# A change to a kernel

A Trainium2 kernel in raw Bass. Each change is traced through the code before it is run; then its result is given, and at the end why.

## The inputs

From the reference program:

~~~python
kernel_name = 'mk_rec_standalone_d1_rec_r8_1de338'
_drawn_inputs = setup_inputs
def setup_inputs(seed: int=0):
    np.random.seed(seed)
    _w = jnp.asarray
    def _rec_inputs():
        import jax
        import jax.numpy as jnp
        _rk = jax.random.key(seed)
        r_hist_items = -0.000161372 + 0.999968 * jax.random.normal(jax.random.fold_in(_rk, 1), (2048, 200, 128), jnp.float32)
        r_hist_mask = jax.random.bernoulli(jax.random.fold_in(_rk, 2), 0.5013, (2048, 200))
        r_hist_age_hours = jax.random.uniform(jax.random.fold_in(_rk, 3), (2048, 200), jnp.float32, 0.0, 168)
        r_hist_popularity = jax.random.uniform(jax.random.fold_in(_rk, 4), (2048, 200), jnp.float32, 0.0, 0.999999)
        return (r_hist_items, r_hist_mask, r_hist_age_hours, r_hist_popularity)
    r_hist_items, r_hist_mask, r_hist_age_hours, r_hist_popularity = _rec_inputs()
    def _L0_rec_setup():
        import jax, jax.numpy as jnp
        import numpy as np
        B, T, D = (512, 200, 128)
        K_SHORT = 5
        key = jax.random.key(seed)
        ks = jax.random.split(key, 8)
        hist_items = jax.random.normal(ks[0], (B, T, D), dtype=jnp.float32)
        hist_mask = jax.random.randint(ks[1], (B, T), 0, 2).astype(bool)
        hist_mask = hist_mask.at[:, 0].set(True)
        hist_age_hours = jax.random.uniform(ks[2], (B, T), dtype=jnp.float32) * 168.0
        hist_popularity = jax.random.uniform(ks[3], (B, T), dtype=jnp.float32)
        s = 1.0 / float(np.sqrt(D))
        Wq = jax.random.normal(ks[4], (D, D), dtype=jnp.float32) * s
        Wk = jax.random.normal(ks[5], (D, D), dtype=jnp.float32) * s
        Wv = jax.random.normal(ks[6], (D, D), dtype=jnp.float32) * s
        gate_w = jax.random.normal(ks[7], (1, 2), dtype=jnp.float32) * 0.5
        gate_b = jnp.zeros((1,), dtype=jnp.float32)
        ln_gamma = jnp.ones((D,), dtype=jnp.float32)
        ln_beta = jnp.zeros((D,), dtype=jnp.float32)
        decay_alpha = jnp.asarray(0.05, dtype=jnp.float32)
        return {'hist_items': hist_items, 'hist_mask': hist_mask, 'hist_age_hours': hist_age_hours, 'hist_popularity': hist_popularity, 'Wq': Wq, 'Wk': Wk, 'Wv': Wv, 'gate_w': gate_w, 'gate_b': gate_b, 'ln_gamma': ln_gamma, 'ln_beta': ln_beta, 'decay_alpha': decay_alpha}
    _L0_rec_all = _L0_rec_setup()
    _L0_rec_in = {k: v for k, v in _L0_rec_all.items() if k in ('Wq', 'Wk', 'Wv', 'gate_w', 'gate_b', 'ln_gamma', 'ln_beta', 'decay_alpha')}
    del _L0_rec_all
    return {'r_hist_items': r_hist_items, 'r_hist_mask': r_hist_mask, 'r_hist_age_hours': r_hist_age_hours, 'r_hist_popularity': r_hist_popularity, 'L0_rec_Wq': _L0_rec_in['Wq'], 'L0_rec_Wk': _L0_rec_in['Wk'], 'L0_rec_Wv': _L0_rec_in['Wv'], 'L0_rec_gate_w': _L0_rec_in['gate_w'], 'L0_rec_gate_b': _L0_rec_in['gate_b'], 'L0_rec_ln_gamma': _L0_rec_in['ln_gamma'], 'L0_rec_ln_beta': _L0_rec_in['ln_beta'], 'L0_rec_decay_alpha': _L0_rec_in['decay_alpha']}
def setup_inputs(seed=0):
    import zlib
    import numpy as np
    out = dict(_drawn_inputs(seed))
    spreads = {'L0_rec_ln_gamma': (1.0, 0.2), 'L0_rec_ln_beta': (0.0, 0.1)}
    factors = {'r_hist_popularity': 64.0, 'L0_rec_gate_w': 8.0}
    for name, (base, spread) in spreads.items():
        noise = np.random.default_rng([zlib.crc32(name.encode()), seed]).standard_normal(out[name].shape)
        drawn = base * np.exp(spread * noise) if base else spread * noise
        out[name] = jnp.asarray(drawn.astype(out[name].dtype))
    for name, factor in factors.items():
        out[name] = (out[name] * factor).astype(out[name].dtype)
    return out
~~~

## The kernel

This version passes the check below. Parts that the changes do not touch are left out, as marked.

~~~python
from contextlib import ExitStack
import concourse.bass as bass
from concourse import mybir
F32 = mybir.dt.float32
BF16 = mybir.dt.bfloat16
I32 = mybir.dt.int32
U8 = mybir.dt.uint8
ALU = mybir.AluOpType
ACT = mybir.ActivationFunctionType
AX_X = mybir.AxisListType.X
P = 128
USERS_PER_CHUNK = 16
CHUNKS = 4
PAIR = 2
STRIP = P // CHUNKS
GROUP = USERS_PER_CHUNK * CHUNKS
BLOCKS = P // USERS_PER_CHUNK
WINDOW = 5
X_SLOTS = 3
UNROLL = 6
TILE_RING = UNROLL // 2
FIRST_LOOP, LOOPS = 5, 4
MASKED = -1.0e30
HALVES = 2
SV = 13
SV_HALF = (SV + 1) // 2
class Step:
    def __init__(self, const, it=None, stride=UNROLL):
        self.const, self.it, self.stride = const, it, stride
# ... lines 30 to 33 left out
    def per(self, n):
        return Step(self.const // n, self.it, self.stride // n)
    def times(self, factor, plus=0):
        if self.it is None:
            return factor * self.const + plus
        return self.it * (factor * self.stride) + (factor * self.const + plus)
    def inside(self, first, end):
        return self.it is not None or first <= self.const < end
def wait(eng, sem, value):
    if not isinstance(value, int) or value > 0:
        eng.wait_ge(sem, value)
def hold(eng, sem, value, held):
    wait(eng, sem, value)
    eng.sem_inc(held, 1)
def run_steps(eng, step, first, last):
    for i in range(first, FIRST_LOOP):
        step(Step(i))
    with eng.Fori(0, LOOPS) as it:
        for u in range(UNROLL):
            step(Step(FIRST_LOOP + u, it))
    for i in range(FIRST_LOOP + UNROLL * LOOPS, last + 1):
        step(Step(i))
def build(nc, items, mask, age, popularity, Wq, Wk, Wv, gate_w, gate_b, ln_gamma, ln_beta, decay_alpha, out):
    USERS, T, D = items.shape
    J = T // BLOCKS
    HALF = [0, (J + 1) // 2, J]
    GROUPS = USERS // GROUP
    TILES = USERS // P
    SP_ = J - SV
    SCALE = 1.0 / float(D) ** 0.5
# ... lines 64 to 71 left out
    with ctx:
        def sb(name, shape, dt=F32):
            return ctx.enter_context(nc.sbuf_tensor(name, shape, dt))
        def ps(name):
            return ctx.enter_context(nc.psum_tensor(name, [P, 512], F32))
        def sem(name):
            return ctx.enter_context(nc.semaphore(name))
# ... lines 79 to 81 left out
        attn_w = sb("attn_w", [P, CHUNKS, J, USERS_PER_CHUNK])
# ... lines 83 to 91 left out
        exp_sums = sb("exp_sums", [P, CHUNKS])
        sums_sb = sb("sums_sb", [P, D])
        mean_t = sb("mean_t", [P, PAIR * USERS_PER_CHUNK, BLOCKS])
        inv_den = sb("inv_den", [P, 1])
        attended = sb("attended", [P, D])
        attended_t = sb("attended_t", [P, P])
        age_n = sb("age_n", [P, T])
        pop_n = sb("pop_n", [P, T])
# ... lines 100 to 116 left out
        result = sb("result", [P, D])
        ident = sb("ident", [P, P])
        own = sb("own", [P, USERS_PER_CHUNK])
        pick = sb("pick", [P, CHUNKS, USERS_PER_CHUNK])
        pick2 = sb("pick2", [P, PAIR, USERS_PER_CHUNK])
        times_i = maskf[:, :].bitcast(I32)
        times = sb("times", [P, T])
        base_i = sb("base_i", [P, 1], I32)
# ... lines 125 to 136 left out
        attn_ps = ps("attn_ps")
        turn_ps = ps("turn_ps")
        max_ps = ps("max_ps")
        val_ps = ps("val_ps")
        mean_t_ps = turn_ps[:, 0:PAIR * USERS_PER_CHUNK]
        max_t_ps = max_ps[0:CHUNKS, 0:P]
        max_p_ps = max_ps[:, P:P + CHUNKS]
        attended_t_ps = val_ps[:, 0:P]
        long_ps = val_ps[:, P:P + D]
        x_loaded = [[sem(f"x_loaded{s}_{n}") for n in range(2 * HALVES)] for s in range(X_SLOTS)]
        x_free = sem("x_free")
        users_loaded = sem("users_loaded")
        consts_loaded = sem("consts_loaded")
        consts_built = sem("consts_built")
# ... lines 151 to 153 left out
        psum_cleared = sem("psum_cleared")
# ... lines 155 to 172 left out
        shifted = sem("shifted")
        exps_ready = sem("exps_ready")
        attn_w_ready = sem("attn_w_ready")
        exp_sums_ready = sem("exp_sums_ready")
        attn_sums_ready = sem("attn_sums_ready")
        inv_den_ready = sem("inv_den_ready")
        attended_ready = sem("attended_ready")
        attended_turned = sem("attended_turned")
# ... lines 181 to 193 left out
        row_idx_ready = sem("row_idx_ready")
# ... lines 195 to 200 left out
        row_base_moved = sem("row_base_moved")
        window_loaded = sem("window_loaded")
        short_sums = sem("short_sums")
# ... lines 204 to 208 left out
        held = {e: sem(f"held_{e}") for e in ("sync", "gpsimd", "vector")}
# ... lines 210 to 214 left out
        def _(sp):
            def load_users(k):
                hold(sp, ctx_sums, k.times(2), held["sync"])
                hold(sp, age_exp_ready, k.times(1), held["sync"])
                at = k.times(1)
                sp.dma_start(mask_n[:, :], mask_t[at]).then_inc(users_loaded, 16)
                sp.dma_start(age_n[:, :], age_t[at]).then_inc(users_loaded, 16)
                sp.dma_start(pop_n[:, :], pop_t[at]).then_inc(users_loaded, 16)
            def load_rows(g, h):
                for q in range(HALVES):
                    hold(sp, x_free, g.times(1, 1 - X_SLOTS), held["sync"])
                    sp.dma_start(x[g.const % X_SLOTS][:, PAIR * h:PAIR * (h + 1), HALF[q]:HALF[q + 1], :]
                                 .rearrange("p c j d -> p c (j d)"),
                                 items_g[g.times(1)][:, PAIR * h:PAIR * (h + 1), HALF[q] * D:HALF[q + 1] * D])\
                      .then_inc(x_loaded[g.const % X_SLOTS][HALVES * h + q], 16)
            def spread_logs(k):
                hold(sp, logs_summed, k.times(1, 1), held["sync"])
# ... lines 232 to 238 left out
            def step(i):
                if i.const % 2 == 0 and i.inside(-2, GROUPS - 2):
                    load_users((i + 2).per(2))
                if i.inside(0, GROUPS):
                    load_rows(i, 0)
                    load_rows(i, 1)
                if i.const % 2 == 0 and i.inside(-2, GROUPS - 2):
                    spread_logs((i + 2).per(2))
            run_steps(sp, step, -2, GROUPS - 1)
        @block.gpsimd
        def _(pool):
            nc.gpsimd.memset(ident[:, :], 0.0).then_inc(consts_built, 1)
            nc.gpsimd.memset(pick[:, :, :], 0.0).then_inc(consts_built, 1)
            nc.gpsimd.memset(own[:, :], 1.0).then_inc(consts_built, 1)
            nc.gpsimd.memset(ones8[:, :], 1.0).then_inc(consts_built, 1)
            nc.gpsimd.memset(tiny[:, 0:1], 1e-12).then_inc(consts_built, 1)
            nc.gpsimd.memset(tiny[:, 1:2], 1e-5).then_inc(consts_built, 1)
            nc.gpsimd.iota(times_i, [[1, T]], base=0, channel_multiplier=0).then_inc(consts_built, 1)
            nc.gpsimd.iota(base_i[:, :], [[0, 1]], base=0, channel_multiplier=T).then_inc(consts_built, 1)
            nc.gpsimd.memset(pick2[:, :, :], 0.0).then_inc(consts_built, 1)
            pool.wait_ge(consts_built, 9)
            nc.gpsimd.affine_select(out=ident[:, :], in_=ident[:, :], compare_op=ALU.not_equal, fill=1.0, base=0,
                                    pattern=[[-1, P]], channel_multiplier=1).then_inc(consts_built, 1)
            nc.gpsimd.affine_select(out=pick[:, :, :], in_=pick[:, :, :], compare_op=ALU.not_equal, fill=1.0, base=0,
                                    pattern=[[-STRIP, CHUNKS], [-1, USERS_PER_CHUNK]], channel_multiplier=1)\
                .then_inc(consts_built, 1)
            nc.gpsimd.affine_select(out=own[:, :], in_=own[:, :], compare_op=ALU.is_ge, fill=0.0, base=0,
                                    pattern=[[-BLOCKS, USERS_PER_CHUNK]], channel_multiplier=1).then_inc(consts_built, 1)
            nc.gpsimd.affine_select(out=pick2[:, :, :], in_=pick2[:, :, :], compare_op=ALU.not_equal, fill=1.0, base=0,
                                    pattern=[[-2 * STRIP, PAIR], [-1, USERS_PER_CHUNK]], channel_multiplier=1)\
                .then_inc(consts_built, 1)
            pool.wait_ge(consts_built, 13)
            nc.gpsimd.affine_select(out=pick2[:, :, :], in_=pick2[:, :, :], compare_op=ALU.not_equal, fill=1.0,
                                    base=-STRIP, pattern=[[-2 * STRIP, PAIR], [-1, USERS_PER_CHUNK]],
                                    channel_multiplier=1).then_inc(consts_built, 1)
            nc.gpsimd.affine_select(out=own[:, :], in_=own[:, :], compare_op=ALU.is_ge, fill=0.0, base=BLOCKS - 1,
                                    pattern=[[BLOCKS, USERS_PER_CHUNK]], channel_multiplier=-1)\
                .then_inc(consts_built, 1)
            pool.wait_ge(weights_ps, 2)
            def multiply(g, c):
                wait(pool, query_copied, g.times(2, c // PAIR + 1))
                wait(pool, scored_a, g.times(CHUNKS, c + 1 - 2))
                nc.gpsimd.tensor_tensor(products[c % 2][:, :, :], x[g.const % X_SLOTS][:, c, SV:J, :],
                                        query_sb[c // PAIR][:, c % PAIR:c % PAIR + 1, :].to_broadcast([P, SP_, D]), ALU.mult)\
                    .then_inc(products_ready, 1)
# ... lines 284 to 293 left out
            def sum_logs(k):
                wait(pool, log_ready, k.times(1, 1))
                wait(pool, penalty_ready, k.times(1, 1))
                nc.gpsimd.tensor_tensor(logs_n[:, :, 0:J], decay[:, :].rearrange("p (t j) -> p t j", t=BLOCKS),
                                        logs_n[:, :, 0:J], ALU.add)\
                    .then_inc(logs_summed, 1)
            def fetch_windows(k):
                wait(pool, row_idx_ready, k.times(1, 1))
                hold(pool, short_sums, k.times(WINDOW + 1), held["gpsimd"])
                for w in range(WINDOW):
                    nc.gpsimd.indirect_dma_start(
                        out=window[:, w, :], out_offset=None, in_=rows[:, :],
                        in_offset=bass.IndirectOffsetOnAxis(ap=row_idx[k.const % TILE_RING][:, 0:1], axis=0),
                        element_offset=w * D).then_inc(window_loaded, 16)
            def step(i):
                odd = i.const % 2 == 1
                if (i - 1).inside(0, GROUPS):
                    multiply(i - 1, 2)
                if not odd and i.inside(-2, GROUPS - 2):
                    sum_logs((i + 2).per(2))
                if (i - 1).inside(0, GROUPS):
                    multiply(i - 1, 3)
                if odd and i.inside(3, GROUPS + 3):
                    fetch_windows((i - 3).per(2))
                if i.inside(0, GROUPS):
                    multiply(i, 0)
                    multiply(i, 1)
                if odd and i.inside(-3, GROUPS - 3):
                    mask_decay((i + 3).per(2))
            run_steps(pool, step, -3, GROUPS + 2)
        @block.scalar
        def _(act):
            nc.scalar.preload_act_table_set("natural_log_exp_and_others")
# ... lines 327 to 334 left out
            act.wait_ge(alpha_v, 2)
            nc.scalar.activation(alpha[:, 3:4], alpha[:, 2:3], ACT.Exp, scale=-1.0).then_inc(alpha_a, 1)
            act.wait_ge(alpha_a, 1)
            nc.scalar.activation(alpha[:, 4:5], alpha[:, 3:4], ACT.Ln, bias=1.0).then_inc(alpha_a, 1)
            act.wait_ge(alpha_v, 5)
            act.wait_ge(consts_built, 9)
            def exp_age(k):
                wait(act, users_loaded, k.times(48, 48))
                wait(act, logs_summed, k.times(1))
                nc.scalar.activation(decay[:, :], age_n[:, :], ACT.Exp, scale=alpha[:, 7:8]).then_inc(age_exp_ready, 1)
            def log_decay(k):
                wait(act, decay_ready, k.times(1, 1))
                nc.scalar.activation(decay[:, :], decay[:, :], ACT.Ln, bias=tiny[:, 0:1]).then_inc(log_ready, 1)
            def exp_gate(k):
                wait(act, gate_chain, k.times(5, 5))
                nc.scalar.activation(ez, abs_z, ACT.Exp, scale=-1.0).then_inc(gate_exp, 1)
            def sum_products(g, c, first, end):
                if first == 0:
                    wait(act, products_ready, g.times(CHUNKS, c + 1))
                for j in range(first, end):
                    ins = nc.scalar.activation(products[c % 2][:, j, :], products[c % 2][:, j, :], ACT.Copy,
                                               accum_out=raw[g.const % 2][:, c, SV + j:SV + j + 1])
                if end == SP_:
                    ins.then_inc(scored_a, 1)
            def exponentials(g):
                wait(act, shifted, g.times(1, 1))
                wait(act, exp_sums_ready, g.times(1))
                wait(act, attn_w_ready, g.times(1))
                nc.scalar.activation(exps[:, :, :], logits[:, :, :], ACT.Exp).then_inc(exps_ready, 1)
            def copy_attended(g):
                wait(act, inv_den_ready, g.times(1, 1))
                wait(act, attended_turned, g.times(1))
                nc.scalar.activation(attended[:, :], attn_ps[:, 0:D], ACT.Copy, scale=inv_den[:, 0:1])\
                    .then_inc(attended_ready, 1)
            def copy_attended_t(k):
                wait(act, attended_turned, k.times(2, 2))
                wait(act, long_ready, k.times(1))
                nc.scalar.activation(attended_t[:, :], attended_t_ps, ACT.Copy).then_inc(attended_copied, 1)
            def copy_sums(g, h):
                wait(act, sums_ready, g.times(2, h + 1))
                wait(act, mean_turned, g.times(2, h))
                nc.scalar.activation(sums_sb[:, :], sums_ps[h][:, 0:D], ACT.Copy).then_inc(sums_copied, 1)
            def copy_mean(g, h):
                wait(act, mean_turned, g.times(2, h + 1))
                wait(act, query_ready, g.times(2, h))
                nc.scalar.activation(mean_t[:, :, :], mean_t_ps.rearrange("p (b t) -> p b t", t=1)
                                     .to_broadcast([P, PAIR * USERS_PER_CHUNK, BLOCKS]), ACT.Copy)\
                    .then_inc(mean_copied, 1)
            def copy_query(g, h):
                wait(act, products_ready, g.times(CHUNKS, PAIR * (h + 1) - CHUNKS))
                wait(act, query_ready, g.times(2, h + 1))
                nc.scalar.activation(query_sb[h][:, :, :].rearrange("p c d -> p (c d)"), query_ps[h][:, 0:PAIR * D],
                                     ACT.Copy).then_inc(query_copied, 1)
            def inverse_deviation(k):
                wait(act, stats_ready, k.times(2, 2))
                nc.scalar.activation(ln_var, mean_var1, ACT.Ln, bias=tiny[:, 1:2]).then_inc(ln_var_ready, 1)
                wait(act, ln_var_ready, k.times(1, 1))
                nc.scalar.activation(rstd, ln_var, ACT.Exp, scale=-0.5).then_inc(rstd_ready, 1)
            def store(k):
                wait(act, result_ready, k.times(1, 1))
                act.dma_start(out_t[k.times(1)], result[:, :]).then_inc(stored, 16)
            def step(i):
                odd = i.const % 2 == 1
                load, behind = i.inside(0, GROUPS), (i - 1).inside(0, GROUPS)
                logs, kl = not odd and i.inside(-2, GROUPS - 2), (i + 2).per(2)
                gates, kg = odd and i.inside(-1, GROUPS - 1), (i + 1).per(2)
                finish, kf = not odd and i.inside(4, GROUPS + 4), (i - 4).per(2)
                if odd and i.inside(5, GROUPS + 5):
                    store((i - 5).per(2))
                if logs:
                    log_decay(kl)
                if behind:
                    sum_products(i - 1, 1, 0, 5)
                if load:
                    copy_sums(i, 0)
                if behind:
                    sum_products(i - 1, 1, 5, 10)
                if load:
                    copy_mean(i, 0)
                if behind:
                    sum_products(i - 1, 1, 10, SP_)
                    sum_products(i - 1, 2, 0, 3)
                if load:
                    copy_query(i, 0)
                if behind:
                    sum_products(i - 1, 2, 3, SP_)
                if behind:
                    sum_products(i - 1, 3, 0, SP_)
                if finish:
                    inverse_deviation(kf)
                if (i - 2).inside(0, GROUPS):
                    copy_attended(i - 2)
                if gates:
                    exp_gate(kg)
                if load:
                    copy_sums(i, 1)
                    sum_products(i, 0, 0, 5)
                    copy_mean(i, 1)
                    sum_products(i, 0, 5, 10)
                if odd and i.inside(3, GROUPS + 3):
                    copy_attended_t((i - 3).per(2))
                if load:
                    copy_query(i, 1)
                if behind:
                    exponentials(i - 1)
                if load:
                    sum_products(i, 0, 10, SP_)
                if odd and i.inside(-3, GROUPS - 3):
                    exp_age((i + 3).per(2))
            run_steps(act, step, -3, GROUPS + 3)
            act.wait_ge(stored, 16 * TILES)
        @block.tensor
        def _(pe):
            pe.wait_ge(consts_loaded, 16 * 8)
            pe.wait_ge(consts_built, 14)
            pe.matmul(max_ps[:, 0:D], wq_sb, wk_sb, start=True, stop=True).then_inc(weights_ps, 1)
            pe.transpose(val_ps[:, 0:D], wv_sb, ident[:, :]).then_inc(weights_ps, 1)
            pe.wait_ge(weights_ready, 2)
            pe.wait_ge(psum_cleared, 4)
            def masked_sums(g, h, q):
                if q == 0:
# ... lines 456 to 465 left out
                if q == HALVES - 1:
                    mm.then_inc(sums_ready, 1)
            def turn_sums(g, h):
                wait(pe, sums_copied, g.times(2, h + 1))
                pe.matmul(mean_t_ps, sums_sb[:, :], pick2[:, :, :].rearrange("p c b -> p (c b)"),
                          start=True, stop=True).then_inc(mean_turned, 1)
            def queries(g, h):
                wait(pe, mean_copied, g.times(2, h + 1))
                wait(pe, scored_v, g.times(2 * CHUNKS, 2 * (PAIR * (h + 1) - CHUNKS)))
                for c in range(PAIR):
                    users = mean_t[:, USERS_PER_CHUNK * c:USERS_PER_CHUNK * (c + 1), :]
                    mm = pe.matmul(query_ps[h][:, D * c:D * (c + 1)], users.rearrange("p b t -> p (b t)"),
                                   qk[:, :], start=True, stop=True)
                mm.then_inc(query_ready, 1)
            def turn_maxes(g):
                wait(pe, maxes_ready, g.times(1, 1))
                pe.transpose(max_t_ps, maxes[:, :], ident[:, :]).then_inc(maxes_turned, 1)
            def spread_gmax(g):
                wait(pe, gmax_ready, g.times(2, 2))
                pe.matmul(max_p_ps, gmax_wide[:, :, :].rearrange("c b t -> c (b t)"),
                          ident[0:CHUNKS, 0:CHUNKS], start=True, stop=True).then_inc(gmax_spread, 1)
            def attention_sums(g, first, end):
                if first == 0:
                    wait(pe, attn_w_ready, g.times(1, 1))
                    wait(pe, attended_ready, g.times(1))
                for j in range(first, end):
                    for c in range(CHUNKS):
                        mm = pe.matmul(attn_ps[STRIP * c:STRIP * c + USERS_PER_CHUNK, 0:D],
                                       attn_w[:, c, j, :], x[g.const % X_SLOTS][:, c, j, :],
                                       start=(j == 0), stop=(j == J - 1))
                if end == J:
                    mm.then_inc(x_free, 1)
                    wait(pe, exp_sums_ready, g.times(1, 1))
                    for c in range(CHUNKS):
                        mm = pe.matmul(attn_ps[STRIP * c:STRIP * c + USERS_PER_CHUNK, D:D + 1],
                                       own[:, :], exp_sums[:, c:c + 1], start=True, stop=True)
                    mm.then_inc(attn_sums_ready, 1)
            def turn_attended(g):
                wait(pe, attended_ready, g.times(1, 1))
                wait(pe, attended_copied, g.per(2).times(1))
                wait(pe, short_sums, g.per(2).times(WINDOW + 1))
                h = g.const % 2
                pe.matmul(attended_t_ps[:, GROUP * h:GROUP * (h + 1)], attended[:, :],
                          pick[:, :, :].rearrange("p c b -> p (c b)"), start=True, stop=True)\
                    .then_inc(attended_turned, 1)
            def project_values(k):
                wait(pe, attended_copied, k.times(1, 1))
                pe.matmul(long_ps, attended_t[:, :], wv_t[:, :], start=True, stop=True).then_inc(long_ready, 1)
            def step(i):
                load, attend, g = i.inside(0, GROUPS), (i - 2).inside(0, GROUPS), i - 2
                if i.const % 2 == 0 and i.inside(4, GROUPS + 4):
                    project_values((i - 4).per(2))
                if load:
                    masked_sums(i, 0, 0)
                    masked_sums(i, 0, 1)
                if attend:
                    attention_sums(g, 0, 8)
                if load:
                    turn_sums(i, 0)
                if attend:
                    attention_sums(g, 8, 18)
                if load:
                    queries(i, 0)
                if attend:
                    attention_sums(g, 18, J)
                if load:
                    masked_sums(i, 1, 0)
                    masked_sums(i, 1, 1)
                if attend:
                    turn_attended(g)
                if load:
                    turn_sums(i, 1)
                if (i - 1).inside(0, GROUPS):
                    turn_maxes(i - 1)
                if load:
                    queries(i, 1)
                if (i - 1).inside(0, GROUPS):
                    spread_gmax(i - 1)
            run_steps(pe, step, 0, GROUPS + 2)
        @block.vector
        def _(dve):
            for bank in (sums_ps[0], sums_ps[1], attn_ps):
                nc.vector.memset(bank[:, :], 0.0).then_inc(psum_cleared, 1)
            dve.wait_ge(psum_cleared, 3)
            nc.vector.memset(attn_ps[:, D:D + 1], 1.0).then_inc(psum_cleared, 1)
            dve.wait_ge(consts_built, 9)
            nc.vector.tensor_copy(times[:, :], times_i).then_inc(consts_cast, 1)
            nc.vector.tensor_copy(row_base[:, :], base_i[:, :]).then_inc(consts_cast, 1)
            dve.wait_ge(consts_loaded, 16 * 8)
# ... lines 555 to 580 left out
            def score(g, c, first, end):
                h = c // PAIR
                if first == 0 and c % PAIR == 0:
                    wait(dve, query_copied, g.times(2, h + 1))
                for j in range(first, end):
                    if j in (0, SV_HALF):
                        wait(dve, scored_v, g.times(2 * CHUNKS, 2 * c - 1 + (j > 0)))
                    ins = nc.vector.tensor_tensor_reduce(
                        unused_v[:, j, :], x[g.const % X_SLOTS][:, c, j, :], query_ps[h][:, D * (c % PAIR):D * (c % PAIR + 1)],
                        1.0, 0.0, ALU.mult, ALU.add, raw[g.const % 2][:, c, j:j + 1])
                    if j in (SV_HALF - 1, SV - 1):
                        ins.then_inc(scored_v, 1)
# ... lines 593 to 615 left out
            def shift(g):
                wait(dve, gmax_spread, g.times(1, 1))
                nc.vector.tensor_tensor(logits[:, :, :], logits[:, :, :],
                                        max_p_ps.rearrange("p (c j) -> p c j", j=1).to_broadcast([P, CHUNKS, J]),
                                        ALU.subtract).then_inc(shifted, 1)
            def build_attention_weights(g):
                wait(dve, exps_ready, g.times(1, 1))
                wait(dve, x_free, g.times(1))
                nc.vector.tensor_tensor(
                    attn_w[:, :, :, :].rearrange("p c j b -> p (c j) b"),
                    exps[:, :, :].rearrange("p c (j b) -> p (c j) b", b=1).to_broadcast([P, CHUNKS * J, USERS_PER_CHUNK]),
                    own[:, :].rearrange("p (j b) -> p j b", j=1).to_broadcast([P, CHUNKS * J, USERS_PER_CHUNK]),
                    ALU.mult).then_inc(attn_w_ready, 1)
                wait(dve, attn_sums_ready, g.times(1))
                nc.vector.tensor_reduce(exp_sums[:, :], exps[:, :, :], AX_X, ALU.add).then_inc(exp_sums_ready, 1)
            def invert_denominators(g):
                wait(dve, attn_sums_ready, g.times(1, 1))
                wait(dve, attended_ready, g.times(1))
                nc.vector.reciprocal(inv_den[:, :], attn_ps[:, D:D + 1]).then_inc(inv_den_ready, 1)
            def count_masks(k):
                wait(dve, users_loaded, k.times(48, 48))
                wait(dve, decay_ready, k.times(1))
                wait(dve, penalty_ready, k.times(1))
                nc.vector.tensor_scalar(maskf[:, :], mask_n[:, :], 1.0, None, ALU.mult, ALU.add, accum_out=cnt)\
                    .then_inc(maskf_ready, 1)
# ... lines 641 to 660 left out
            def window_weights(k):
                wait(dve, user_windows, k.times(4, 3))
                wait(dve, row_base_moved, k.times(1))
                nc.vector.tensor_tensor(row_idx[k.const % TILE_RING][:, :], start, row_base[:, :], ALU.add)\
                    .then_inc(row_idx_ready, 1)
                nc.vector.tensor_scalar(win_w[:, :], times[:, 0:WINDOW], denom, inv_denom, ALU.is_lt, ALU.mult)\
                    .then_inc(user_windows, 1)
# ... lines 668 to 753 left out
            def step(i):
                g, d, odd = i - 1, i - 1, i.const % 2 == 1
                behind, ahead = g.inside(0, GROUPS), i.inside(0, GROUPS)
                logs, kl = not odd and i.inside(-2, GROUPS - 2), (i + 2).per(2)
                gates, kg = odd and i.inside(-1, GROUPS - 1), (i + 1).per(2)
                finish, kf = not odd and i.inside(4, GROUPS + 4), (i - 4).per(2)
                def part(c, first, end):
                    if c >= PAIR and behind:
                        score(g, c, first, end)
                    if c < PAIR and ahead:
                        score(i, c, first, end)
                part(2, 0, 2)
                if logs:
                    bound_counts(kl)
                if gates:
                    window_weights(kg)
# ... lines 770 to 805 left out
                    gate_magnitude(kg)
                if finish:
                    measure_all(kf)
                part(0, 0, 2)
                if (i - 2).inside(0, GROUPS):
                    invert_denominators(i - 2)
                if (i + 1).inside(0, GROUPS):
                    build_mask_weights(i + 1)
                part(0, 2, 5)
# ... lines 815 to 853 left out
                    build_attention_weights(d)
                if gates:
                    gate_weights(kg)
                if odd and i.inside(-3, GROUPS - 3):
                    count_masks((i + 3).per(2))
                part(1, 11, SV)
            run_steps(dve, step, -3, GROUPS + 2)
_INS = ["r_hist_items", "r_hist_mask", "r_hist_age_hours", "r_hist_popularity", "L0_rec_Wq", "L0_rec_Wk",
        "L0_rec_Wv", "L0_rec_gate_w", "L0_rec_gate_b", "L0_rec_ln_gamma", "L0_rec_ln_beta", "L0_rec_decay_alpha"]
def kernel(**inputs):
# ... lines 864 to 868 left out
    for name in _INS:
# ... lines 870 to 873 left out
        args.append(nc.dram_tensor(f"in_{name}_dram", a.shape, mybir.dt.from_np(a.dtype), kind="ExternalInput").ap())
    users, _, dims = inputs["r_hist_items"].shape
    out = nc.dram_tensor("out_0_dram", (users, dims), F32, kind="ExternalOutput").ap()
# ... lines 877 to 880 left out
~~~

## The check

Each version is built for the chip and then run in the instruction-level simulator with its race detector on. The run must end, and the outputs must be finite and agree with the reference within bounds. A version can fail by a data race, a semaphore race, a deadlock, NaN or inf, wrong values, a read of memory that it has not written, or a refusal by the build. The simulator fills memory that was never written with NaN and refuses most reads of bytes that still belong to an earlier tile.

## Change 1, to the kernel above

~~~diff
--- before.py
+++ after.py
@@ -92,8 +92,8 @@
         exp_sums = sb("exp_sums", [P, CHUNKS])
         sums_sb = sb("sums_sb", [P, D])
         mean_t = sb("mean_t", [P, PAIR * USERS_PER_CHUNK, BLOCKS])
-        inv_den = sb("inv_den", [P, 1])
-        attended = sb("attended", [P, D])
+        inv_den = sb("inv_den", [P, 2])
+        attended = sb("attended", [P, 2, D])
         attended_t = sb("attended_t", [P, P])
         age_n = sb("age_n", [P, T])
         pop_n = sb("pop_n", [P, T])
@@ -117,8 +117,7 @@
         result = sb("result", [P, D])
         ident = sb("ident", [P, P])
         own = sb("own", [P, USERS_PER_CHUNK])
-        pick = sb("pick", [P, CHUNKS, USERS_PER_CHUNK])
-        pick2 = sb("pick2", [P, PAIR, USERS_PER_CHUNK])
+        pick = sb("pick", [P, PAIR, USERS_PER_CHUNK])
         times_i = maskf[:, :].bitcast(I32)
         times = sb("times", [P, T])
         base_i = sb("base_i", [P, 1], I32)
@@ -138,11 +137,12 @@
         turn_ps = ps("turn_ps")
         max_ps = ps("max_ps")
         val_ps = ps("val_ps")
+        dens_ps = attn_ps[:, 0:PAIR * (D + 1)].rearrange("p (h w) -> p h w", h=PAIR)[:, :, D]
         mean_t_ps = turn_ps[:, 0:PAIR * USERS_PER_CHUNK]
         max_t_ps = max_ps[0:CHUNKS, 0:P]
         max_p_ps = max_ps[:, P:P + CHUNKS]
         attended_t_ps = val_ps[:, 0:P]
-        long_ps = val_ps[:, P:P + D]
+        long_ps = max_ps[:, P + CHUNKS:P + CHUNKS + D]
         x_loaded = [[sem(f"x_loaded{s}_{n}") for n in range(2 * HALVES)] for s in range(X_SLOTS)]
         x_free = sem("x_free")
         users_loaded = sem("users_loaded")
@@ -221,8 +221,8 @@
                 sp.dma_start(age_n[:, :], age_t[at]).then_inc(users_loaded, 16)
                 sp.dma_start(pop_n[:, :], pop_t[at]).then_inc(users_loaded, 16)
             def load_rows(g, h):
+                hold(sp, x_free, g.times(2, h + 1 - 2 * X_SLOTS), held["sync"])
                 for q in range(HALVES):
-                    hold(sp, x_free, g.times(1, 1 - X_SLOTS), held["sync"])
                     sp.dma_start(x[g.const % X_SLOTS][:, PAIR * h:PAIR * (h + 1), HALF[q]:HALF[q + 1], :]
                                  .rearrange("p c j d -> p c (j d)"),
                                  items_g[g.times(1)][:, PAIR * h:PAIR * (h + 1), HALF[q] * D:HALF[q + 1] * D])\
@@ -255,20 +255,16 @@
             nc.gpsimd.memset(tiny[:, 1:2], 1e-5).then_inc(consts_built, 1)
             nc.gpsimd.iota(times_i, [[1, T]], base=0, channel_multiplier=0).then_inc(consts_built, 1)
             nc.gpsimd.iota(base_i[:, :], [[0, 1]], base=0, channel_multiplier=T).then_inc(consts_built, 1)
-            nc.gpsimd.memset(pick2[:, :, :], 0.0).then_inc(consts_built, 1)
-            pool.wait_ge(consts_built, 9)
+            pool.wait_ge(consts_built, 8)
             nc.gpsimd.affine_select(out=ident[:, :], in_=ident[:, :], compare_op=ALU.not_equal, fill=1.0, base=0,
                                     pattern=[[-1, P]], channel_multiplier=1).then_inc(consts_built, 1)
-            nc.gpsimd.affine_select(out=pick[:, :, :], in_=pick[:, :, :], compare_op=ALU.not_equal, fill=1.0, base=0,
-                                    pattern=[[-STRIP, CHUNKS], [-1, USERS_PER_CHUNK]], channel_multiplier=1)\
-                .then_inc(consts_built, 1)
             nc.gpsimd.affine_select(out=own[:, :], in_=own[:, :], compare_op=ALU.is_ge, fill=0.0, base=0,
                                     pattern=[[-BLOCKS, USERS_PER_CHUNK]], channel_multiplier=1).then_inc(consts_built, 1)
-            nc.gpsimd.affine_select(out=pick2[:, :, :], in_=pick2[:, :, :], compare_op=ALU.not_equal, fill=1.0, base=0,
+            nc.gpsimd.affine_select(out=pick[:, :, :], in_=pick[:, :, :], compare_op=ALU.not_equal, fill=1.0, base=0,
                                     pattern=[[-2 * STRIP, PAIR], [-1, USERS_PER_CHUNK]], channel_multiplier=1)\
                 .then_inc(consts_built, 1)
-            pool.wait_ge(consts_built, 13)
-            nc.gpsimd.affine_select(out=pick2[:, :, :], in_=pick2[:, :, :], compare_op=ALU.not_equal, fill=1.0,
+            pool.wait_ge(consts_built, 11)
+            nc.gpsimd.affine_select(out=pick[:, :, :], in_=pick[:, :, :], compare_op=ALU.not_equal, fill=1.0,
                                     base=-STRIP, pattern=[[-2 * STRIP, PAIR], [-1, USERS_PER_CHUNK]],
                                     channel_multiplier=1).then_inc(consts_built, 1)
             nc.gpsimd.affine_select(out=own[:, :], in_=own[:, :], compare_op=ALU.is_ge, fill=0.0, base=BLOCKS - 1,
@@ -306,20 +302,20 @@
                         in_offset=bass.IndirectOffsetOnAxis(ap=row_idx[k.const % TILE_RING][:, 0:1], axis=0),
                         element_offset=w * D).then_inc(window_loaded, 16)
             def step(i):
-                odd = i.const % 2 == 1
+                even, odd = i.const % 2 == 0, i.const % 2 == 1
+                if even and i.inside(-2, GROUPS - 2):
+                    sum_logs((i + 2).per(2))
                 if (i - 1).inside(0, GROUPS):
                     multiply(i - 1, 2)
-                if not odd and i.inside(-2, GROUPS - 2):
-                    sum_logs((i + 2).per(2))
-                if (i - 1).inside(0, GROUPS):
                     multiply(i - 1, 3)
-                if odd and i.inside(3, GROUPS + 3):
-                    fetch_windows((i - 3).per(2))
+                if even and i.inside(4, GROUPS + 4):
+                    fetch_windows((i - 4).per(2))
                 if i.inside(0, GROUPS):
                     multiply(i, 0)
-                    multiply(i, 1)
                 if odd and i.inside(-3, GROUPS - 3):
                     mask_decay((i + 3).per(2))
+                if i.inside(0, GROUPS):
+                    multiply(i, 1)
             run_steps(pool, step, -3, GROUPS + 2)
         @block.scalar
         def _(act):
@@ -337,7 +333,7 @@
             act.wait_ge(alpha_a, 1)
             nc.scalar.activation(alpha[:, 4:5], alpha[:, 3:4], ACT.Ln, bias=1.0).then_inc(alpha_a, 1)
             act.wait_ge(alpha_v, 5)
-            act.wait_ge(consts_built, 9)
+            act.wait_ge(consts_built, 8)
             def exp_age(k):
                 wait(act, users_loaded, k.times(48, 48))
                 wait(act, logs_summed, k.times(1))
@@ -364,8 +360,10 @@
             def copy_attended(g):
                 wait(act, inv_den_ready, g.times(1, 1))
                 wait(act, attended_turned, g.times(1))
-                nc.scalar.activation(attended[:, :], attn_ps[:, 0:D], ACT.Copy, scale=inv_den[:, 0:1])\
-                    .then_inc(attended_ready, 1)
+                for h in range(2):
+                    ins = nc.scalar.activation(attended[:, h, :], attn_ps[:, (D + 1) * h:(D + 1) * h + D], ACT.Copy,
+                                               scale=inv_den[:, h:h + 1])
+                ins.then_inc(attended_ready, 1)
             def copy_attended_t(k):
                 wait(act, attended_turned, k.times(2, 2))
                 wait(act, long_ready, k.times(1))
@@ -394,59 +392,60 @@
                 wait(act, result_ready, k.times(1, 1))
                 act.dma_start(out_t[k.times(1)], result[:, :]).then_inc(stored, 16)
             def step(i):
-                odd = i.const % 2 == 1
+                even, odd = i.const % 2 == 0, i.const % 2 == 1
                 load, behind = i.inside(0, GROUPS), (i - 1).inside(0, GROUPS)
-                logs, kl = not odd and i.inside(-2, GROUPS - 2), (i + 2).per(2)
                 gates, kg = odd and i.inside(-1, GROUPS - 1), (i + 1).per(2)
-                finish, kf = not odd and i.inside(4, GROUPS + 4), (i - 4).per(2)
-                if odd and i.inside(5, GROUPS + 5):
-                    store((i - 5).per(2))
-                if logs:
-                    log_decay(kl)
-                if behind:
-                    sum_products(i - 1, 1, 0, 5)
+                prepare, kp = odd and i.inside(-3, GROUPS - 3), (i + 3).per(2)
+                finish, kf = odd and i.inside(5, GROUPS + 5), (i - 5).per(2)
+                if even and i.inside(6, GROUPS + 6):
+                    store((i - 6).per(2))
+                if behind:
+                    sum_products(i - 1, 1, 0, 3)
+                if (i - 3).inside(0, GROUPS):
+                    copy_attended(i - 3)
+                if behind:
+                    sum_products(i - 1, 1, 3, 8)
                 if load:
                     copy_sums(i, 0)
                 if behind:
-                    sum_products(i - 1, 1, 5, 10)
+                    sum_products(i - 1, 1, 8, SP_)
                 if load:
                     copy_mean(i, 0)
                 if behind:
-                    sum_products(i - 1, 1, 10, SP_)
-                    sum_products(i - 1, 2, 0, 3)
+                    sum_products(i - 1, 2, 0, 5)
                 if load:
                     copy_query(i, 0)
-                if behind:
-                    sum_products(i - 1, 2, 3, SP_)
-                if behind:
-                    sum_products(i - 1, 3, 0, SP_)
+                if even and i.inside(4, GROUPS + 4):
+                    copy_attended_t((i - 4).per(2))
+                if behind:
+                    sum_products(i - 1, 2, 5, SP_)
+                    sum_products(i - 1, 3, 0, 6)
+                if prepare:
+                    exp_age(kp)
+                if behind:
+                    sum_products(i - 1, 3, 6, SP_)
                 if finish:
                     inverse_deviation(kf)
-                if (i - 2).inside(0, GROUPS):
-                    copy_attended(i - 2)
                 if gates:
                     exp_gate(kg)
                 if load:
+                    sum_products(i, 0, 0, 4)
                     copy_sums(i, 1)
-                    sum_products(i, 0, 0, 5)
+                    sum_products(i, 0, 4, 8)
                     copy_mean(i, 1)
-                    sum_products(i, 0, 5, 10)
-                if odd and i.inside(3, GROUPS + 3):
-                    copy_attended_t((i - 3).per(2))
-                if load:
+                if behind:
+                    exponentials(i - 1)
+                if load:
+                    sum_products(i, 0, 8, SP_)
                     copy_query(i, 1)
-                if behind:
-                    exponentials(i - 1)
-                if load:
-                    sum_products(i, 0, 10, SP_)
-                if odd and i.inside(-3, GROUPS - 3):
-                    exp_age((i + 3).per(2))
-            run_steps(act, step, -3, GROUPS + 3)
+                if prepare:
+                    log_decay(kp)
+            run_steps(act, step, -3, GROUPS + 4)
             act.wait_ge(stored, 16 * TILES)
         @block.tensor
         def _(pe):
             pe.wait_ge(consts_loaded, 16 * 8)
-            pe.wait_ge(consts_built, 14)
+            pe.wait_ge(consts_built, 13)
             pe.matmul(max_ps[:, 0:D], wq_sb, wk_sb, start=True, stop=True).then_inc(weights_ps, 1)
             pe.transpose(val_ps[:, 0:D], wv_sb, ident[:, :]).then_inc(weights_ps, 1)
             pe.wait_ge(weights_ready, 2)
@@ -467,7 +466,7 @@
                     mm.then_inc(sums_ready, 1)
             def turn_sums(g, h):
                 wait(pe, sums_copied, g.times(2, h + 1))
-                pe.matmul(mean_t_ps, sums_sb[:, :], pick2[:, :, :].rearrange("p c b -> p (c b)"),
+                pe.matmul(mean_t_ps, sums_sb[:, :], pick[:, :, :].rearrange("p c b -> p (c b)"),
                           start=True, stop=True).then_inc(mean_turned, 1)
             def queries(g, h):
                 wait(pe, mean_copied, g.times(2, h + 1))
@@ -484,71 +483,81 @@
                 wait(pe, gmax_ready, g.times(2, 2))
                 pe.matmul(max_p_ps, gmax_wide[:, :, :].rearrange("c b t -> c (b t)"),
                           ident[0:CHUNKS, 0:CHUNKS], start=True, stop=True).then_inc(gmax_spread, 1)
-            def attention_sums(g, first, end):
-                if first == 0:
+            def attention_sums(g, h, first, end):
+                if h == 0 and first == 0:
                     wait(pe, attn_w_ready, g.times(1, 1))
                     wait(pe, attended_ready, g.times(1))
+                at_h = (D + 1) * h
                 for j in range(first, end):
-                    for c in range(CHUNKS):
-                        mm = pe.matmul(attn_ps[STRIP * c:STRIP * c + USERS_PER_CHUNK, 0:D],
-                                       attn_w[:, c, j, :], x[g.const % X_SLOTS][:, c, j, :],
-                                       start=(j == 0), stop=(j == J - 1))
+                    for c in range(PAIR):
+                        at = STRIP * (2 * c + j % 2)
+                        mm = pe.matmul(attn_ps[at:at + USERS_PER_CHUNK, at_h:at_h + D],
+                                       attn_w[:, PAIR * h + c, j, :], x[g.const % X_SLOTS][:, PAIR * h + c, j, :],
+                                       start=(j < 2), stop=(j >= J - 2))
                 if end == J:
                     mm.then_inc(x_free, 1)
-                    wait(pe, exp_sums_ready, g.times(1, 1))
-                    for c in range(CHUNKS):
-                        mm = pe.matmul(attn_ps[STRIP * c:STRIP * c + USERS_PER_CHUNK, D:D + 1],
-                                       own[:, :], exp_sums[:, c:c + 1], start=True, stop=True)
-                    mm.then_inc(attn_sums_ready, 1)
+            def softmax_denominators(g):
+                wait(pe, exp_sums_ready, g.times(1, 1))
+                for h in range(2):
+                    for c in range(PAIR):
+                        for at in (2 * STRIP * c, 2 * STRIP * c + STRIP):
+                            mm = pe.matmul(attn_ps[at:at + USERS_PER_CHUNK, (D + 1) * h + D:(D + 1) * (h + 1)],
+                                           own[:, :], exp_sums[:, PAIR * h + c:PAIR * h + c + 1],
+                                           start=True, stop=True)
+                mm.then_inc(attn_sums_ready, 1)
             def turn_attended(g):
                 wait(pe, attended_ready, g.times(1, 1))
                 wait(pe, attended_copied, g.per(2).times(1))
-                wait(pe, short_sums, g.per(2).times(WINDOW + 1))
-                h = g.const % 2
-                pe.matmul(attended_t_ps[:, GROUP * h:GROUP * (h + 1)], attended[:, :],
-                          pick[:, :, :].rearrange("p c b -> p (c b)"), start=True, stop=True)\
-                    .then_inc(attended_turned, 1)
+                for h in range(2):
+                    at = GROUP * (g.const % 2) + PAIR * USERS_PER_CHUNK * h
+                    mm = pe.matmul(attended_t_ps[:, at:at + PAIR * USERS_PER_CHUNK], attended[:, h, :],
+                                   pick[:, :, :].rearrange("p c b -> p (c b)"), start=True, stop=True)
+                mm.then_inc(attended_turned, 1)
             def project_values(k):
                 wait(pe, attended_copied, k.times(1, 1))
+                wait(pe, shifted, k.times(2, 4))
                 pe.matmul(long_ps, attended_t[:, :], wv_t[:, :], start=True, stop=True).then_inc(long_ready, 1)
             def step(i):
                 load, attend, g = i.inside(0, GROUPS), (i - 2).inside(0, GROUPS), i - 2
-                if i.const % 2 == 0 and i.inside(4, GROUPS + 4):
-                    project_values((i - 4).per(2))
+                if i.const % 2 == 1 and i.inside(5, GROUPS + 5):
+                    project_values((i - 5).per(2))
                 if load:
                     masked_sums(i, 0, 0)
                     masked_sums(i, 0, 1)
                 if attend:
-                    attention_sums(g, 0, 8)
+                    attention_sums(g, 0, 0, 12)
                 if load:
                     turn_sums(i, 0)
                 if attend:
-                    attention_sums(g, 8, 18)
+                    attention_sums(g, 0, 12, J)
                 if load:
                     queries(i, 0)
-                if attend:
-                    attention_sums(g, 18, J)
+                if (i - 3).inside(0, GROUPS):
+                    turn_attended(i - 3)
                 if load:
                     masked_sums(i, 1, 0)
                     masked_sums(i, 1, 1)
+                if (i - 1).inside(0, GROUPS):
+                    turn_maxes(i - 1)
                 if attend:
-                    turn_attended(g)
+                    attention_sums(g, 1, 0, 12)
                 if load:
                     turn_sums(i, 1)
                 if (i - 1).inside(0, GROUPS):
-                    turn_maxes(i - 1)
+                    spread_gmax(i - 1)
+                if attend:
+                    attention_sums(g, 1, 12, J)
+                    softmax_denominators(g)
                 if load:
                     queries(i, 1)
-                if (i - 1).inside(0, GROUPS):
-                    spread_gmax(i - 1)
-            run_steps(pe, step, 0, GROUPS + 2)
+            run_steps(pe, step, 0, GROUPS + 3)
         @block.vector
         def _(dve):
             for bank in (sums_ps[0], sums_ps[1], attn_ps):
                 nc.vector.memset(bank[:, :], 0.0).then_inc(psum_cleared, 1)
             dve.wait_ge(psum_cleared, 3)
-            nc.vector.memset(attn_ps[:, D:D + 1], 1.0).then_inc(psum_cleared, 1)
-            dve.wait_ge(consts_built, 9)
+            nc.vector.memset(dens_ps, 1.0).then_inc(psum_cleared, 1)
+            dve.wait_ge(consts_built, 8)
             nc.vector.tensor_copy(times[:, :], times_i).then_inc(consts_cast, 1)
             nc.vector.tensor_copy(row_base[:, :], base_i[:, :]).then_inc(consts_cast, 1)
             dve.wait_ge(consts_loaded, 16 * 8)
@@ -620,7 +629,7 @@
                                         ALU.subtract).then_inc(shifted, 1)
             def build_attention_weights(g):
                 wait(dve, exps_ready, g.times(1, 1))
-                wait(dve, x_free, g.times(1))
+                wait(dve, x_free, g.times(2))
                 nc.vector.tensor_tensor(
                     attn_w[:, :, :, :].rearrange("p c j b -> p (c j) b"),
                     exps[:, :, :].rearrange("p c (j b) -> p (c j) b", b=1).to_broadcast([P, CHUNKS * J, USERS_PER_CHUNK]),
@@ -631,7 +640,7 @@
             def invert_denominators(g):
                 wait(dve, attn_sums_ready, g.times(1, 1))
                 wait(dve, attended_ready, g.times(1))
-                nc.vector.reciprocal(inv_den[:, :], attn_ps[:, D:D + 1]).then_inc(inv_den_ready, 1)
+                nc.vector.reciprocal(inv_den[:, :], dens_ps).then_inc(inv_den_ready, 1)
             def count_masks(k):
                 wait(dve, users_loaded, k.times(48, 48))
                 wait(dve, decay_ready, k.times(1))
@@ -756,13 +765,15 @@
                 behind, ahead = g.inside(0, GROUPS), i.inside(0, GROUPS)
                 logs, kl = not odd and i.inside(-2, GROUPS - 2), (i + 2).per(2)
                 gates, kg = odd and i.inside(-1, GROUPS - 1), (i + 1).per(2)
-                finish, kf = not odd and i.inside(4, GROUPS + 4), (i - 4).per(2)
+                finish, kf = odd and i.inside(5, GROUPS + 5), (i - 5).per(2)
                 def part(c, first, end):
                     if c >= PAIR and behind:
                         score(g, c, first, end)
                     if c < PAIR and ahead:
                         score(i, c, first, end)
                 part(2, 0, 2)
+                if (i - 3).inside(0, GROUPS):
+                    invert_denominators(i - 3)
                 if logs:
                     bound_counts(kl)
                 if gates:
@@ -806,9 +817,9 @@
                     gate_magnitude(kg)
                 if finish:
                     measure_all(kf)
+                if odd and i.inside(-3, GROUPS - 3):
+                    count_masks((i + 3).per(2))
                 part(0, 0, 2)
-                if (i - 2).inside(0, GROUPS):
-                    invert_denominators(i - 2)
                 if (i + 1).inside(0, GROUPS):
                     build_mask_weights(i + 1)
                 part(0, 2, 5)
@@ -854,10 +865,8 @@
                     build_attention_weights(d)
                 if gates:
                     gate_weights(kg)
-                if odd and i.inside(-3, GROUPS - 3):
-                    count_masks((i + 3).per(2))
                 part(1, 11, SV)
-            run_steps(dve, step, -3, GROUPS + 2)
+            run_steps(dve, step, -3, GROUPS + 3)
 _INS = ["r_hist_items", "r_hist_mask", "r_hist_age_hours", "r_hist_popularity", "L0_rec_Wq", "L0_rec_Wk",
         "L0_rec_Wv", "L0_rec_gate_w", "L0_rec_gate_b", "L0_rec_ln_gamma", "L0_rec_ln_beta", "L0_rec_decay_alpha"]
 def kernel(**inputs):
~~~

### Trace

1. Hunks in order.
- `inv_den` becomes [P, 2] and `attended` [P, 2, D]. `pick` shrinks to [P, PAIR, 16] and takes over from `pick2`.
- `dens_ps` is a view of `attn_ps` columns D and 2D+1. `long_ps` moves from `val_ps` to `max_ps` columns 132..259.
- `load_rows` waits `x_free` at two counts per group.
- gpsimd constants: 8, 11 and 13 replace 9, 13 and 14. Its `step` is reordered and `fetch_windows` moves one step later.
- scalar: `copy_attended` uses two activations, one step later. `copy_attended_t`, `finish`, `store`, `log_decay` and `exp_age` move, and the last step becomes GROUPS+4 for this engine.
- tensor: attention sums are split by h and by parity of j; `softmax_denominators` is new; `turn_attended` loses its `short_sums` wait; `project_values` gains `wait(pe, shifted, k.times(2, 4))` and moves to odd steps. The last step is GROUPS+3.
- vector: `dens_ps` is set and inverted, the `x_free` wait doubles, `count_masks`, `invert_denominators` and `finish` move, and the last step is GROUPS+3.

2. Constants. Eight initial increments: ident, pick, own, ones8, two of tiny, two iotas. Three selects give 11, and two more give 13. The PE wait of 13 covers both final selects, and the vector and scalar waits of 8 cover every initial write. `pick` is 1 where p = 64c+b or 64c+32+b, as `pick2` was. These counts agree.

3. Sizes: USERS = 2048, so GROUPS = 32, TILES = 16, J = 25 (T/8) and D = 128. The loop covers i = 5..28, and the tail starts at 29.

4. Attention accumulators. For h = 0 and 1, `at_h` is 0 and 129, so the values occupy 0..127 and 129..256 and the denominators are columns 128 and 257. All fit in 512. `dens_ps` takes columns D of each 129-wide half, which is the same two columns. For j even the strips are 0 and 64; for j odd 32 and 96. `start=(j < 2)` starts each quadrant once, and `stop` is set for j = 23 and 24, one per parity. Does h = 1's start spoil h = 0? The Trainium skill's PSUM page says a start clears bits, not data, over bank and quadrant, and h = 0 is complete by then. The denominators come last, each a single matmul. Closed.

5. Are inactive rows safe? Partitions 16..31 of a strip keep the memset 0 and denominator 1, giving attended 0. Their `pick` rows are 0 as well. The row pairs at 64c+b and 64c+32+b each carry a partial sum scaled by the same inverse denominator, and `pick` adds them. The output columns 64*(g%2)+32h+16c+b keep the user order. Closed.

6. Order on `attn_ps`. PE at step i writes for g = i-2 after `attended_ready` reaches i-2, meaning `copy_attended(i-3)` is done. That copy waits `inv_den_ready` i-2, set by vector `invert_denominators(i-3)` near the start of its step i. Both need `attn_sums_ready` from PE step i-1, and the copy also `attended_turned` i-3 from that step. No cycle here, and the bank is not read while it is written.

7. `attended` reuse: `copy_attended(g)` waits `attended_turned` g, so group g-1 was turned. The two activations write disjoint halves and the last carries the increment; ScalarE's queue is in order. `turn_attended(g)` for g = 0 and 1 waits 0, and for g = 2 waits `attended_copied` 1, set by `copy_attended_t(0)` on scalar step 4. PE reaches it on step 5 and `attended_turned` 2 was reached on PE step 4. Closed.

8. `x_free` now rises twice per group. `load_rows(3, 0)` waits 6+1-6 = 1 and h = 1 waits 2. PE's order makes these the halves of group 0. `build_attention_weights(g)` waits 2g, both halves of g-1. Closed.

9. `long_ps` shares a bank with `max_t_ps` and `max_p_ps`. At PE step 2k+5, `project_values(k)` precedes `turn_maxes(2k+4)`; the last reader of the bank is `shift(2k+3)`. The wait `shifted >= 2k+4` covers it: for k = 0, 4 shifts, groups 0..3; for k = 7 (i = 19, inside the loop), 18 shifts, groups 0..17. Columns 132..259 do not overlap the others.

10. Does that wait have a producer on the last trips? PE runs `run_steps(pe, step, 0, GROUPS + 3)`, so the tail is i = 29..35. The condition is odd i with `i.inside(5, GROUPS + 5)`, which is 5 <= i < 37.
- i = 31: k = 13, wait 30. i = 33: k = 14, wait 32.
- i = 35: k = (35-5)/2 = 15, `k.times(2, 4)` = 34.

`shifted` rises by one in `shift(g)`, with g from 0 to 31. The consumer `wait(act, shifted, g.times(1, 1))` ends at 32 for g = 31, consistent with one increment per group. So the count stops at 32 while PE waits for 34.

11. Could something clamp it? `wait` skips only values at or below 0; 34 is issued as written. The call of `shift` is in the left-out part of the vector `step`, but its body needs `gmax_spread` g+1, and `spread_gmax` on PE is guarded by `(i - 1).inside(0, GROUPS)`, 32 times. A 33rd shift would itself block. Nothing printed raises `shifted` further.

12. What follows: `long_ready` never reaches 16. Tile 15's finish and `result_ready` cannot follow, `store(15)` of scalar step 36 cannot run, and `act.wait_ge(stored, 16 * TILES)` is never met. PE stands for ever.

13. Remaining places. Where the vector engine reads `long_ps` relative to `partition_maxes` is left out, so the bank order against `turn_maxes` cannot be settled. `row_idx` slot k%3 is rewritten by `window_weights(k+3)` near the start of vector step 2k+5, while `fetch_windows(k)` is issued on gpsimd step 2k+4. Vector `part(2, 0, 2)` at step 2k+5 waits `query_copied` 2(2k+4)+2, which scalar sets after summing `products` made by `multiply(2k+4, 0)`, issued after the fetch. That orders the issue but not the DMA's completion, and where the window sums wait is left out. This is a possible race only.

14. `log_decay` after `exp_age` in one odd step waits `decay_ready` k+1, from gpsimd `mask_decay` of the same step, placed before `multiply(i, 1)`. It needs `exp_age`, which scalar issues before `sum_products(i, 0, ...)`, and that needs only `multiply(i, 0)`. No cycle is visible.

15. Weighing: the unmet wait in step 10 holds on every schedule, on the last tile. The row-index and `max_ps` orders are possible faults on unseen lines. The forecast is a hang on the tensor engine at `shifted >= 34`.

Verdict before the run: it deadlocks (chance of passing: 3 in 100).

### Result

The version failed with a data race.

~~~text
RaceCondition: Single-core race (core 0)
WRITE(row_idx0) without proper synchronization with prior op READ(row_idx0) that updates window_loaded to 80, but this WRITE only waited on window_loaded >= 0.
Prior Instruction I-577 :  PL DMACopy out=[dt.float32@window_set+512:[[640, 128], [1, 128]]] in=[dt.float32@in_r_hist_items_dram_set:[[128, 409600], [1, 128]], dt.int32@row_idx0_set:[[1, 128], [1, 1]], R[Pool_last_index_575]] queue=qPoolDynamic mode=Copy oob_is_err=True cce_op=AluOpType.bypass single_packet=False ant_dge_precooked=False  update:S[window_loaded]+=16
Current Instruction I-6394 : DVE TensorTensor wait:S[row_base_moved]>=R[DVE_tmp_6391] out=[dt.int32@row_idx0_set:[[1, 128], [1, 1]]] in=[dt.float32@u_set+7:[[28, 128], [1, 1]], dt.float32@row_base_set:[[1, 128], [1, 1]]] op=AluOpType.add  update:S[row_idx_ready]++1
~~~

## Trying a fix

Step 13 found it: DVE's `window_weights(3)` rewrites `row_idx0` (I-6394) without waiting for the `window_loaded` count of 80 by which `fetch_windows(0)` ends its reads (I-577). The rewrite needs `80 * (k - 2)`. Step 10's unmet `shifted` wait is mended too.

~~~diff
--- before.py
+++ after.py
@@ -516,5 +516,5 @@
             def project_values(k):
                 wait(pe, attended_copied, k.times(1, 1))
-                wait(pe, shifted, k.times(2, 4))
+                wait(pe, shifted, k.times(2, 4) if k.inside(0, TILES - 1) else GROUPS)
                 pe.matmul(long_ps, attended_t[:, :], wv_t[:, :], start=True, stop=True).then_inc(long_ready, 1)
             def step(i):
@@ -669,4 +669,5 @@
                     .then_inc(scale_ready, 1)
             def window_weights(k):
+                wait(dve, window_loaded, k.times(16 * WINDOW, -2 * 16 * WINDOW))
                 wait(dve, user_windows, k.times(4, 3))
                 wait(dve, row_base_moved, k.times(1))
~~~

The added wait is skipped for k = 0 to 2 and asks 80 at k = 3, after the five reads of slot 0. Its fetch is issued one gpsimd step earlier, so no cycle is visible, and the next fetch is held by `short_sums`. The last tile now asks 32 shifts, all that exist. The remaining risk is the `max_ps` bank shared by `long_ps` and the maxes, whose vector readers are left out, and other moved work on unseen lines. Chance of passing: 72 in 100.

The patched version passed the check.

The run bears out both hunks together: no race, and the program ends. Neither hunk was tested alone, so the hang is shown by arithmetic only, and the patched version was not run on a chip. The second hunk cures the race: the vector queue stands at `window_weights(k)` until tile k-3's five loads land. That no later tile's increments can fill this count rests on `short_sums`, and the lines that raise it are left out. The first hunk caps tile 15's wait at `GROUPS` and leaves the other tiles' waits as change 1 wrote them.

## Why change 1 failed

In the passing kernel, `turn_attended(2)` at PE step 4 waited for `short_sums` 6. `queries(4, 1)` followed it, and vector step 5 begins by waiting for `query_copied` 10. Tile 0's window sums, which likely wait for its loads, ran in that kernel on vector step 4, since `finish` was on even steps, ahead of `window_weights(3)` on vector step 5, and so were over before slot 0 was rewritten. Change 1 removed that wait, moved the fetch a step later, and moved `finish` to odd steps, where tile 0's window sums come behind `window_weights(3)` in vector step 5. It also moved `turn_attended(2)` to PE step 5, behind `queries(4, 1)`, so the wait kept inside it would no longer have ordered the rewrite.

The rule is that a DMA's read is not over when the DMA is issued; a wait for its full semaphore count shows that it is. It comes from the message and agrees with the Trainium skill's DMA page. Whether a chip is harmed is unclear: that turns on when the Q7 cores have finished reading the indices, relative to the later `multiply`.

For the second fault, a wait may ask no more than the increments that the program ever makes.

The trace in hindsight. The forecast in step 15 was wrong in its ranking. Step 13 named the exact pair, and even that the products chain "orders the issue but not the DMA's completion", then left it as "a possible race only", since an unseen wait might cover it. Step 1 recorded that `turn_attended` "loses its `short_sums` wait", but no step traced what `wait(pe, short_sums, g.per(2).times(WINDOW + 1))` had protected. Step 1 also recorded that `finish` moves: following it from vector step 4 to vector step 5 would have shown that tile 0's window sums now come behind `window_weights(3)`, and that the printed body of `window_weights` has no wait on `window_loaded`.

The second fault, in steps 10 to 12, recounts correctly, though no run shows the hang. The patched version does not have it. It sits at PE step 35, long after the race at vector step 5, so the race comes first.

To carry over. When a change removes or moves a wait, or moves a DMA that reads a ring of tiles, trace what the old place ordered through the other engines, and check that the slot's next writer still comes after the DMA's full semaphore count. Settle a possible fault in an early step before forecasting a hang on the last tile.
